# A change to a kernel

A Trainium2 kernel in raw Bass. Each change is traced through the code before it is run; then its result is given, and at the end why.

## The inputs

From the reference program:

~~~python
kernel_name = 'mk_flamingo_gated_d2_seqx_r8_3b70f5'
~~~

The reference program's inputs, by name, type and shape:

~~~text
x: float32 [32, 128, 128]
ctx_1024: float32 [32, 128, 128]
g_xattn: float32 [2]
g_ffn: float32 [2]
L0_xattn_ifgate_w: float32 [16, 384]
L0_xattn_ifgate_b: float32 [16]
L0_xattn_outnorm_w: float32 [128]
L0_ffn_W1: float32 [512, 128]
L0_ffn_b1: float32 [512]
L0_ffn_W2: float32 [128, 512]
L0_ffn_b2: float32 [128]
L1_ffn_gate_weight: float32 [8, 128]
L1_ffn_w1: float32 [8, 512, 128]
L1_ffn_b1: float32 [8, 512]
L1_ffn_w2: float32 [8, 128, 512]
L1_ffn_b2: float32 [8, 128]
~~~

## The kernel

This version passes the check below. Parts that the changes do not touch are left out, as marked.

~~~python
from contextlib import ExitStack
import concourse.bass as bass
import concourse.mybir as mybir
F32 = mybir.dt.float32
BF16 = mybir.dt.bfloat16
I32 = mybir.dt.int32
U32 = mybir.dt.uint32
ALU = mybir.AluOpType
ACT = mybir.ActivationFunctionType
AX = mybir.AxisListType.X
P = 128
B = 32
D = 128
NH, DH = 8, 16
HID = 512
NC = HID // P
E = 8
G4 = B // 4
TOK = B * P
KTH = 4 * 128 * 6
MAGIC = 12582912.0
BIG = 1e30
LN_EPS, NORM_EPS, BACKEND_EPS = 1e-5, 1e-6, 5e-5
GATE_CAP = 15.0
VW = DH + 1
# ... lines 26 to 30 left out
def program(nc, x, ctx_, g_x, g_f, if_w, if_b, on_w, a_w1, a_b1, a_w2, a_b2, gate_w, m_w1, m_b1, m_w2, m_b2, out):
    with ExitStack() as stack:
        def sb(name, shape, dt=F32):
            return stack.enter_context(nc.sbuf_tensor(name, shape, dt))
        def sem(name):
            return stack.enter_context(nc.semaphore(name))
        def dram(name, shape, dt):
            return nc.dram_tensor(name, shape, dt)
        xs = sb("xs", [P, B, D])
        cs = sb("cs", [P, B, D])
        xn_w1 = sb("xn_w1", [P, B * D])
        kT_w2 = sb("kT_w2", [P, B * D])
        A = sb("A", [P, 16384])
        Bm = sb("Bm", [P, 14848])
        slab = sb("slab", [P, 2048])
        slab2 = sb("slab2", [P, 512])
        PS = stack.enter_context(nc.psum_tensor("PS", [P, 8, 512], F32))
        xn = xn_w1[:].rearrange("p (b d) -> p b d", b=B)
        kT = kT_w2
        qT = A[:, 0:4096]
        bmask = A[:, 8192:10240].bitcast(BF16).rearrange("p (k h t) -> p k h t", k=4, h=NH)
        av = A[:, 10240:12288].rearrange("p (w g t) -> p w g t", w=2, g=G4)
        av_res = A[:, 12288:14336].rearrange("p (w g t) -> p w g t", w=2, g=G4)
        av_cut = A[:, 14336:15360].bitcast(BF16).rearrange("p (w g t) -> p w g t", w=2, g=G4)
        av_part = A[:, 15360:16384].bitcast(BF16).rearrange("p (w g t) -> p w g t", w=2, g=G4)
        vaug = Bm[:, 0:4352].rearrange("p (b w) -> p b w", b=B)
        oall = Bm[:, 4352:8704].rearrange("p (b w) -> p b w", b=B)
# ... lines 58 to 64 stand in the diff
        xqT = Bm[:, 10240:12288].bitcast(BF16)
        xT2 = Bm[:, 0:1024].rearrange("p (s t) -> p s t", s=2)
        xTsq = Bm[:, 1024:2048].rearrange("p (s t) -> p s t", s=2)
        dsq = Bm[:, 2048:6144].rearrange("p (b j) -> p b j", b=B)
        dist = Bm[:, 6144:10240].rearrange("p (b j) -> p b j", b=B)
        dring = A[:, 0:8192].rearrange("p (s r j) -> p s r j", s=2, r=RC)
        kb = A[:, 8192:16384].bitcast(BF16).rearrange("p (i j) -> p i j", i=P)
        rring = Bm[:, 0:2 * (RC + 1) * RW].rearrange("p (s r j) -> p s r j", s=2, r=RC + 1)
        o0 = 2 * (RC + 1) * RW
        r9 = Bm[:, o0:o0 + 9 * RW].rearrange("p (r j) -> p r j", r=9)
        o0 += 9 * RW
        ch_m = Bm[:, o0:o0 + 1024].rearrange("p (r j) -> p r j", r=8)
        ch_g = Bm[:, o0 + 1024:o0 + 2048].rearrange("p (r j) -> p r j", r=8)
# ... lines 78 to 95 left out
        identb = sb("identb", [P, P], BF16)
# ... lines 97 to 102 left out
        hidx = sb("hidx", [P, 8], I32)
        hidf = sb("hidf", [P, 8])
        pm = sb("pm", [P, 16])
# ... lines 106 to 111 stand in the diff
        ifb_b = sb("ifb_b", [P, 16])
        onw_b = sb("onw_b", [P, D])
        tgr = sb("tgr", [P, 4])
        tg = sb("tg", [P, 4])
        ab1_n = Bm[0:NC, 9088:9216]
        ab2_b = sb("ab2_b", [P, D])
        gw_n = Bm[0:E, 9216:9344]
        mb1_n = Bm[0:E * NC, 9344:9472]
        b2blk = sb("b2blk", [32, 4, D])
# ... lines 121 to 126 left out
        expnm = sb("expnm", [P, B, NH])
        fin = slab[:, 1280:2048].rearrange("p (k m) -> p k m", k=3)
        kslot = slab2[:, 256:512].rearrange("p (s t) -> p s t", s=2)
        qslot = slab[:, 0:512].rearrange("p (s r t) -> p s r t", s=2, r=2)
# ... lines 131 to 140 stand in the diff
        ee = sb("ee", [B, P + 4])
        rowm = sb("rowm", [B, P])
        pathm = Bm[:, 4096:8192].rearrange("p (b j) -> p b j", b=B)
        hmm = sb("hmm", [P, 2, B])
        selw = A[:, 16000:16384].bitcast(BF16).rearrange("p (k n) -> p k n", k=3)
        eT = sb("eT", [P, 2, B])
        aa_tmp = Bm[:, 10752:14848].rearrange("p (b d) -> p b d", b=B)
        wraw = slab[:, 0:1024].rearrange("p (s c) -> p s c", s=2)
        wcp = slab[:, 1024:2048].rearrange("p (s c) -> p s c", s=2)
        lg = A[:, 15360:15616].rearrange("p (b e) -> p b e", b=B)
        gts = A[:, 15616:15872].rearrange("p (b e) -> p b e", b=B)
        gtT = A[0:32, 15872:16128].rearrange("p (s t) -> p s t", s=2)
# ... lines 153 to 156 left out
        ykept = Bm[:, 0:4096].rearrange("p (e c) -> p e c", e=E)
        gbias = Bm[:, 4096:8192]
# ... lines 159 to 161 left out
        S = {n: sem(n) for n in (
            "pool_step", "dve_step", "act_step",
            "consts_made", "small_in", "b2_in", "small_turned", "small_kept", "tg_in_ready", "tg_ready",
            "csq_done", "bn_done", "ln_sqrt", "ln_done", "q_turned", "c_turned", "q_kept", "k_kept",
# ... lines 166 to 172 stand in the diff
            "x3T_turned", "x3T_kept", "dsum_done", "dsq_ready", "dist_ready", "d_out", "row_done",
            "r_out", "r9_in", "left_ready", "k_made", "k_cut", "k_out", "k_in",
            "track_done", "e_turned", "e_kept", "path_ready", "expanded", "expanded_added",
# ... lines 176 to 183 left out
        def bank(n, a=0, b=512):
            return PS[:, n, a:b]
        def bankb(n):
            return PS[:, n, 0:256].bitcast(BF16)
        def g4(ap, g):
            return ap[:, 4 * g:4 * g + 4]
        def four(ap):
# ... lines 191 to 196 stand in the diff
            if n < E:
                dst, src = four(wraw[:, n % 2, :]), m_w1[n].rearrange("(c p) d -> p c d", c=NC)
            else:
                dst, src = wraw[:, n % 2, :], m_w2[n - E]
            pool.dma_start(dst, src).then_inc(raw_in[n % 2], 16)
        def steps_out(sp, c):
            sp.wait_ge(S["k_cut"], c + 1)
            for q in range(4):
                sp.dma_start(k_dram[:, RC * c + 8 * q:RC * c + 8 * q + 8], ch_d[32 * q:32 * q + 32]).then_inc(S["k_out"], 16)
            sp.wait_ge(S["k_out"], 64 * (c + 1))
            sp.dma_start(kb[0:B, RC * c:RC * c + RC], k_dram[:, RC * c:RC * c + RC]).then_inc(S["k_in"], 16)
        def back_steps(dve, link, c):
# ... lines 209 to 220 left out
            dve.tensor_tensor(ch_d[:, :, 1:P], ch_s[:, :, 1:P], ch_s[:, :, 0:P - 1], ALU.subtract).then_inc(S["k_cut"], 1)
        block = stack.enter_context(nc.Block())
        @block.sync
        def _(sp):
            small = [(ifw_n, if_w), (ifb_b[:], if_b.partition_broadcast(P)),
                     (onw_b[:], on_w.partition_broadcast(P)),
# ... lines 227 to 229 left out
            for c in range(4):
                sp.dma_start(xs[:, 8 * c:8 * c + 8], x[8 * c:8 * c + 8].rearrange("b t d -> t b d")).then_inc(x_in[c], 16)
                sp.dma_start(cs[:, 8 * c:8 * c + 8], ctx_[8 * c:8 * c + 8].rearrange("b t d -> t b d")).then_inc(ctx_in[c], 16)
                if c == 0:
                    for dst, src in small:
                        sp.dma_start(dst, src).then_inc(S["small_in"], 16)
# ... lines 236 to 242 stand in the diff
                sp.wait_ge(S["dist_ready"], g + 1)
                sp.dma_start(d_dram[4 * g:4 * g + 4].rearrange("b i j -> i b j"), g4(dist, g)).then_inc(S["d_out"], 16)
            sp.wait_ge(S["d_out"], 16 * G4)
            for c in range(2):
                sp.dma_start(dring[0:B, c], d_dram[:, RC * c:RC * c + RC]).then_inc(d_in[c], 16)
            for c in range(NRC):
                sp.wait_ge(S["row_done"], RC * (c + 1))
                lo = 0 if c == 0 else 1
                sp.dma_start(r_dram[:, RC * c + lo:RC * c + RC + 1], rring[0:B, c % 2, lo:RC + 1]).then_inc(S["r_out"], 16)
                if c + 2 < NRC:
                    sp.dma_start(dring[0:B, c % 2], d_dram[:, RC * (c + 2):RC * (c + 3)]).then_inc(d_in[c % 2], 16)
                sp.wait_ge(S["r_out"], 16 * (c + 1))
                if c >= 1:
                    sp.wait_ge(S["left_ready"], c)
                for q in range(4):
                    rows = r_dram[:, RC * c + 8 * q:RC * c + 8 * q + 9]
                    sp.dma_start(r9[32 * q:32 * q + 32], rows).then_inc(S["r9_in"], 16)
# ... lines 260 to 262 left out
            for blk in range(2):
                sp.wait_ge(S["bias_added"], blk + 1)
                sp.dma_start(out[4 * blk:4 * blk + 4].rearrange("b t d -> t b d"), g4(xs, blk)).then_inc(S["stored"], 16)
            with sp.Fori(2, G4) as blk:
                sp.wait_ge(S["y_added"], blk * E + (E + 2))
                sp.dma_start(out[bass.ds(blk * 4, 4)].rearrange("b t d -> t b d"),
                             xs[:, bass.ds(blk * 4, 4)]).then_inc(S["stored"], 16)
            sp.wait_ge(S["stored"], 16 * G4)
        @block.gpsimd
        def _(pool):
            steps = [0]
            def link(ins):
                steps[0] += 1
                ins.then_inc(S["pool_step"], 1)
                pool.wait_ge(S["pool_step"], steps[0])
            pool.sem_inc(S["h_low_even"], 2)
            pool.memset(identf[:], 0.0)
            pool.memset(identb[:], 0.0)
            pool.memset(tri[:], 1.0)
            pool.memset(neg[:], 0.0)
            pool.memset(ones[:], 1.0)
# ... lines 284 to 289 stand in the diff
            pool.affine_select(out=identb[:], in_=identb[:], compare_op=ALU.not_equal, fill=1.0, base=0, pattern=line, channel_multiplier=-1)
            pool.affine_select(out=tri[:], in_=tri[:], compare_op=ALU.is_ge, fill=0.0, base=0, pattern=line, channel_multiplier=-1)
            pool.affine_select(out=neg[:], in_=neg[:], compare_op=ALU.is_ge, fill=-BIG, base=0, pattern=line, channel_multiplier=-1).then_inc(S["consts_made"], 1)
            for c in range(4):
                pool.wait_ge(ctx_in[c], 16)
            v4 = vaug.rearrange("p b (h w) -> p (b h) w", h=NH)
# ... lines 296 to 306 stand in the diff
            pool.wait_ge(S["dsum_done"], G4)
            for n in range(2 * E):
                wh, wl = (w1h, w1l) if n < E else (w2h, w2l)
# ... lines 310 to 312 left out
                src = four(wcp[:, n % 2, :])
                link(pool.tensor_scalar(wh[:, n % E], src, 1.0, 0.0, ALU.mult, ALU.add))
                pool.tensor_tensor(wl[:, n % E], src, wh[:, n % E], ALU.subtract).then_inc(S["w_split"], 1)
# ... lines 316 to 333 left out
        def _(act):
            steps = [0]
            def link(ins):
                steps[0] += 1
                ins.then_inc(S["act_step"], 1)
                act.wait_ge(S["act_step"], steps[0])
            def ln(n):
                for h in range(2):
                    act.wait_ge(S["bn_done"], 2 * n + h + 1)
                    act.activation(lnt[:, 5, 16 * h:16 * h + 16], lnt[:, 4, 16 * h:16 * h + 16], ACT.Sqrt, bias=cst[:, 0:1]).then_inc(S["ln_sqrt"], 1)
            act.sem_inc(S["exp_done"], 2)
            act.sem_inc(S["o_kept"], 2)
# ... lines 346 to 350 left out
            act.activation(aa_tmp, cs[:], ACT.Square).then_inc(S["csq_done"], 1)
            ln(0)
            for g in range(G4):
                act.wait_ge(S["c_turned"], g + 1)
                act.activation(kT[:, 512 * g:512 * g + 512], bank(2 + g % 2), ACT.Copy).then_inc(S["k_kept"], 1)
            act.wait_ge(S["gates_biased"], 1)
            act.activation(pre, pre, ACT.Tanh, scale=1.0 / GATE_CAP).then_inc(S["gates_capped"], 1)
            act.wait_ge(S["gates_capped"], 1)
            link(act.activation(nlf, pre[:, :, NH:2 * NH], ACT.Exp, scale=-GATE_CAP))
# ... lines 360 to 365 stand in the diff
                    o = 2 * VW * (m % 2)
                    own = PS[:, 6 + m % 2, o:o + 4 * 7 * VW].rearrange("p (j w) -> p j w", j=4)[:, :, 0:VW]
                    act.activation(oall[:, bass.ds(g * 4 + m // 2, 1), 4 * VW * (m % 2):4 * VW * (m % 2) + 4 * VW]
                                   .rearrange("p b (j w) -> p (b j) w", j=4), own, ACT.Copy).then_inc(S["o_kept"], 1)
                for k in range(4):
                    for half in range(2):
                        u = g * 8 + (2 * k + half)
                        act.wait_ge(S["ld_ready"], u + 1)
                        act.wait_ge(S["prod_done"], u + 1)
                        act.activation(decay[:, half, :], bank(half), ACT.Exp).then_inc(S["exp_done"], 1)
# ... lines 376 to 398 stand in the diff
                for c in range(NC):
                    act.wait_ge(S["ffn1_done"], NC * nb + c + 1)
                    act.activation(hid[:, c, 512 * nb:512 * nb + 512], bank(2 + c), ACT.Gelu, scale=qs[:, 12:13],
                                   bias=small_t[:, 80 + c:81 + c]).then_inc(S["gelu_done"], 1)
            act.wait_ge(S["scale_ready"], 3)
            for nb in range(G4):
                v = hid[:, :, 512 * nb:512 * nb + 512]
                act.activation(v, v, ACT.Identity, scale=qs[:, 16:17], bias=cst[:, 2:3]).then_inc(S["h_scaled"], 1)
            ln(2)
            for g in range(G4 + 1):
                if g < G4:
# ... lines 410 to 413 left out
                    act.activation(xTsq[:, g % 2, :], bank(g % 2), ACT.Square).then_inc(S["x3T_kept"], 1)
                if g >= 1:
                    act.wait_ge(S["dsq_ready"], g)
                    act.activation(g4(dist, g - 1), g4(dsq, g - 1), ACT.Sqrt).then_inc(S["dist_ready"], 1)
            for n in range(2 * E):
# ... lines 419 to 421 left out
                act.activation(wcp[:, n % 2, :], bank(4 + n % 2), ACT.Copy).then_inc(S["raw_kept"], 1)
            ln(3)
            for g in range(G4):
# ... lines 425 to 428 left out
                act.activation(x4f[:, g % 2, :], bank(g % 2), ACT.Copy).then_inc(S["x4_kept"], 1)
            def gelu(blk, e):
                for c in range(NC):
# ... lines 432 to 434 left out
                    act.activation(hf[:, c, :], bank(c), ACT.Gelu_apprx_tanh, bias=b1).then_inc(S["h_gelu"], 1)
            def keep_y(e):
                act.wait_ge(S["y_ready"], e + 3)
                act.activation(ykept[:, e, :], bank(4 + e % 2), ACT.Copy).then_inc(S["y_added"], 1)
# ... lines 439 to 444 left out
            for e in range(1, E + 2):
                if e - 1 < G4:
                    act.wait_ge(S["gt_turned"], e)
                    act.activation(gtT[:, (e - 1) % 2, :], PS[0:32, 6, 0:P], ACT.Copy).then_inc(S["gt_kept"], 1)
                if e >= 2:
                    act.wait_ge(S["gb_done"], e - 1)
                    act.activation(gbias[:, 512 * (e - 2):512 * (e - 1)], bank(7), ACT.Copy).then_inc(S["gb_kept"], 1)
                if e < E:
                    gelu(1, e)
            with act.Fori(2, G4) as blk:
# ... lines 455 to 457 left out
        def _(dve):
            steps = [0]
            def link(ins):
                steps[0] += 1
                ins.then_inc(S["dve_step"], 1)
# ... lines 463 to 492 stand in the diff
                ts(gq[0:2, 2:4], identf[0:2, 0:2], gq[0:2, 0:1], None, ALU.mult).then_inc(S["mm_global"], 1)
                dve.wait_ge(S["mm_spread"], n + 1)
                link(dve.tensor_copy(mm[:, 2:4], bank(7, P, P + 2)))
            def affine(o):
                q = lambda k: qs[:, o + k:o + k + 1]
                link(dve.tensor_tensor(q(0), mm[:, 2:3], mm[:, 3:4], ALU.add))
                link(ts(q(1), q(0), 1.0 / 255.0, 1e-8, ALU.mult, ALU.max))
                link(dve.reciprocal(q(0), q(1)))
                link(ts(q(2), q(0), mm[:, 3:4], MAGIC, ALU.mult, ALU.add))
                link(ts(q(2), q(2), MAGIC, -128.0, ALU.subtract, ALU.add))
                link(ts(q(2), q(2), -128.0, 127.0, ALU.max, ALU.min))
                ts(q(3), q(2), -1.0, MAGIC + 127.0, ALU.mult, ALU.add)
                link(ts(q(2), q(2), -1.0, MAGIC - 128.0, ALU.mult, ALU.add))
            dve.sem_inc(S["prod_done"], 2)
# ... lines 507 to 513 stand in the diff
            ts(pidx[:, 1:2], pidx[:, 0:1], 3, 3, ALU.logical_shift_right, ALU.bitwise_and)
            ts(pidx[:, 2:3], pidx[:, 0:1], 4, 1, ALU.logical_shift_right, ALU.bitwise_and)
            ts(pidx[:, 3:4], pidx[:, 0:1], 7, None, ALU.bitwise_and)
            link(ts(pidx[:, 4:5], pidx[:, 0:1], 5, None, ALU.logical_shift_right))
            ts(pm[:, 0:1], pidx[:, 2:3], 0.0, None, ALU.is_equal)
            ts(pm[:, 1:2], pidx[:, 2:3], 1.0, None, ALU.is_equal)
            ts(pm[:, 2:3], pidx[:, 1:2], 1.0, -1.0, ALU.is_ge, ALU.mult)
            ts(pm[:, 3:4], pidx[:, 1:2], 2.0, -1.0, ALU.is_ge, ALU.mult)
            ts(pm[:, 4:5], pidx[:, 1:2], 3.0, None, ALU.is_lt)
            dve.tensor_copy(pm[:, 5:6], pidx[:, 3:4])
            for k in range(4):
                ts(pm[:, 6 + k:7 + k], pidx[:, 4:5], float(k), None, ALU.is_equal)
# ... lines 526 to 528 left out
            for k in range(4):
                ts(selb[:, k, :], ones[:], pm[:, 6 + k:7 + k], None, ALU.mult)
                ins = ts(bmask[:, k], last(hpos[:], P), pm[:, 6 + k:7 + k], None, ALU.mult)
# ... lines 532 to 537 left out
            ln(0, xs, xn, x_here)
            dve.wait_ge(S["small_turned"], 1)
            link(dve.tensor_copy(small_t[:, 0:92], bank(6, 0, 92)))
            dve.tensor_tensor(wkv[:], small_t[:, 16:32], small_t[:, 32:48], ALU.add).then_inc(S["small_kept"], 1)
            for g in range(G4):
                dve.wait_ge(S["q_turned"], g + 1)
# ... lines 544 to 551 stand in the diff
            link(dve.scalar_tensor_tensor(out=a_tok, in0=pre[:, :, 0:NH], scalar=GATE_CAP, in1=csum, op0=ALU.mult, op1=ALU.add))
            arep = A[:, 12288:13312].rearrange("p (b r h) -> p b r h", b=B, r=4)
            dve.tensor_copy(arep, a_tok.unsqueeze(2).to_broadcast([P, B, 4, NH])).then_inc(S["a_ready"], 1)
            for j in range(2):
# ... lines 556 to 561 left out
            for j in range(2):
                dve.wait_ge(S["m_turned"], j + 1)
                mtok = bank(2 + j).rearrange("p (b r h) -> p b r h", b=16, r=4)[:, :, 0, :]
                ins = dve.tensor_tensor(expnm[:, 16 * j:16 * j + 16, :], ncs[:, 16 * j:16 * j + 16, :], mtok, ALU.subtract)
# ... lines 566 to 570 left out
            link(dve.scalar_tensor_tensor(out=fl(av_res), in0=fl(av_cut), scalar=pm[:, 2:3], in1=fl(av), op0=ALU.mult, op1=ALU.add))
            link(dve.tensor_copy(fl(av_cut), fl(av_res)))
            link(dve.scalar_tensor_tensor(out=fl(av_res), in0=fl(av_cut), scalar=pm[:, 3:4], in1=fl(av_res), op0=ALU.mult, op1=ALU.add))
            link(ts(fl(av_part), fl(av_res), pm[:, 4:5], None, ALU.mult))
# ... lines 575 to 639 stand in the diff
                link(ts(v, v, qs[:, affine_x + 2:affine_x + 3], qs[:, affine_x + 3:affine_x + 4], ALU.max, ALU.min))
                ts(xq[:, 1024 * c:1024 * c + 1024], v, MAGIC, None, ALU.subtract).then_inc(S["xq_ready"], 1)
            for nb in range(G4):
                dve.wait_ge(S["gelu_done"], NC * (nb + 1))
                v = hid[:, :, 512 * nb:512 * nb + 512]
                dve.tensor_reduce(hmm[:, 0, NC * nb:NC * nb + NC], v, AX, ALU.max)
                ins = dve.tensor_reduce(hmm[:, 1, NC * nb:NC * nb + NC], v, AX, ALU.min)
            link(ins)
            dve.tensor_reduce(mm[:, 0:1], hmm[:, 0, :], AX, ALU.max)
            link(dve.tensor_reduce(mm[:, 4:5], hmm[:, 1, :], AX, ALU.min))
            ts(mm[:, 1:2], mm[:, 4:5], -1.0, None, ALU.mult).then_inc(S["mm_ready"], 1)
            spread(2)
# ... lines 652 to 655 left out
            dve.tensor_copy(qs[:, 16:17], qs[:, affine_h:affine_h + 1]).then_inc(S["scale_ready"], 1)
            def add2(nb):
                dve.wait_ge(S["ffn2_done"], nb + 1)
                dve.scalar_tensor_tensor(out=g4(xs, nb), in0=four(bank(nb % 2)), scalar=qs[:, 13:14], in1=g4(xs, nb),
                                         op0=ALU.mult, op1=ALU.add).then_inc(S["ffn2_added"], 1)
            dve.wait_ge(S["b2_added"], 1)
            for nb in range(G4):
# ... lines 663 to 665 left out
                ts(hq[:, :, 512 * nb:512 * nb + 512], v, MAGIC, None, ALU.subtract).then_inc(S["hq_ready"], 1)
# ... lines 667 to 710 left out
            for g in range(G4):
                dve.wait_ge(S["expanded"], g + 1)
                dve.scalar_tensor_tensor(out=g4(xs, g), in0=four(bank(1 + g % 2)), scalar=tg[:, 1:2], in1=g4(xs, g),
                                         op0=ALU.mult, op1=ALU.add).then_inc(S["expanded_added"], 1)
            dve.wait_ge(S["expanded_added"], G4)
            ln(3, xs, x4)
            for g in range(G4):
# ... lines 718 to 720 left out
                dve.tensor_tensor(x4l[:, w], x4f[:, g % 2, :], x4h[:, w], ALU.subtract).then_inc(S["x4_split"], 1)
# ... lines 722 to 758 left out
            def parts(blk, e):
                for c in range(NC):
# ... lines 761 to 769 left out
                    if not (isinstance(blk, int) and blk == 0) and c % 2:
                        dve.wait_ge(S["h_high"], blk * (E * NC) + (e * NC + c + 1))
                        dve.tensor_tensor(hl[:, e % 2, c, :], hf[:, c, :], hh[:, e % 2, c, :], ALU.subtract).then_inc(S["h_low_odd"], 1)
            def gated_sum(blk, e):
                dve.wait_ge(S["y_ready"], blk * E + (e + 3))
                dve.wait_ge(S["y_added"], blk * E + (e + 2))
                for k in range(4):
                    row = xs[:].rearrange("p b d -> p (b d)")[:, bass.ds(blk * 512 + k * P, P)]
# ... lines 778 to 781 left out
            def late_sum(e):
                for k in range(4):
                    if e:
                        dve.wait_ge(S["late_added"], 4 * (e - 1) + k + 1)
                    dve.scalar_tensor_tensor(out=xs[:, k, :], in0=ykept[:, e, P * k:P * k + P], scalar=gts[:, k, e:e + 1], in1=xs[:, k, :],
                                             op0=ALU.mult, op1=ALU.add).then_inc(S["late_added"], 1)
            def bias_sum(blk):
                rows = slice(512 * blk, 512 * blk + 512) if isinstance(blk, int) else bass.ds(blk * 512, 512)
                row = xs[:].rearrange("p b d -> p (b d)")[:, rows]
# ... lines 791 to 826 left out
        def _(pe):
            def spread(n):
                pe.wait_ge(S["mm_ready"], n + 1)
                pe.transpose(PS[0:2, 7, 0:P], mm[:, 0:2], identf[:]).then_inc(S["mm_turned"], 1)
                pe.wait_ge(S["mm_global"], n + 1)
                pe.matmul(bank(7, P, P + 2), ones[0:2, :], gq[0:2, 2:4], start=True, stop=True).then_inc(S["mm_spread"], 1)
            pe.sem_inc(S["sc_ready"], 4)
            pe.sem_inc(S["av_done"], 2)
# ... lines 835 to 842 left out
            for g in range(G4):
# ... lines 844 to 850 left out
                pe.wait_ge(S["ln_done"], g + 1)
                if g >= 2:
                    pe.wait_ge(S["q_kept"], g - 1)
                for k in range(4):
                    ins = pe.transpose(bank(g % 2, P * k, P * k + P), xn[:, 4 * g + k, :], identf[:])
                ins.then_inc(S["q_turned"], 1)
            pe.wait_ge(S["small_kept"], 1)
            for g in range(G4):
                pe.wait_ge(S["q_kept"], g + 1)
                pe.wait_ge(S["k_kept"], g + 1)
                for b in range(4 * g, 4 * g + 4):
                    o = bank(4, 16 * b, 16 * b + 16)
                    w = slice(P * b, P * b + P)
# ... lines 864 to 869 stand in the diff
            for j in range(2):
                for g in range(4):
                    ins = pe.transpose(bank(j, P * g, P * g + P), A[:, 12288 + P * (4 * j + g):12288 + P * (4 * j + g + 1)], identf[:])
# ... lines 873 to 881 left out
            with pe.Fori(0, G4) as g:
                def weigh(k, half):
                    u = g * 8 + (2 * k + half)
                    pe.wait_ge(S["prod_done"], u + 3)
                    pe.wait_ge(S["o_kept"], u + 1)
# ... lines 887 to 889 left out
                    ins.then_inc(S["av_done"], 1)
                for k in range(4):
                    for half in range(2):
                        u = g * 8 + (2 * k + half)
                        pe.wait_ge(S["exp_done"], u + 1)
# ... lines 895 to 898 left out
                        pe.matmul(bank(half), identb[:], rep(neg[:], 4), start=False, stop=True).then_inc(S["ld_ready"], 1)
                        pe.wait_ge(S["prod_done"], u + 1)
                        if half == 0:
                            pe.wait_ge(S["kslot_ready"], g * 4 + (k + 1))
                            pe.wait_ge(S["qslot_ready"], g * 4 + (k + 1))
                        for jj in range(2):
                            r = slice(64 * half + 32 * jj, 64 * half + 32 * jj + 32)
                            ins = pe.matmul(PS[:, 2 + 2 * half + jj, 0:256], kslot[r, k % 2, :], qslot[r, k % 2],
                                            start=True, stop=True)
                        ins.then_inc(S["sc_ready"], 1)
                        if half == 1:
                            weigh(k, 0)
# ... lines 911 to 926 stand in the diff
                    pe.wait_ge(S["xqT_kept"], nb - 1)
                for k in range(4):
                    b = 4 * nb + k
                    ins = pe.transpose(bankb(nb % 2)[:, P * k:P * k + P], xq[:, P * b:P * b + P], identb[:])
                ins.then_inc(S["xq_turned"], 1)
                pe.wait_ge(S["xqT_kept"], nb + 1)
                pe.wait_ge(S["wq_kept"], 2)
# ... lines 934 to 937 left out
            spread(2)
# ... lines 939 to 948 left out
            for g in range(G4 + 1):
                if g < G4:
                    pe.wait_ge(S["ln_done"], 2 * G4 + g + 1)
# ... lines 952 to 986 left out
            for g in range(G4 + 1):
                if g < G4:
                    pe.wait_ge(S["ln_done"], 3 * G4 + g + 1)
# ... lines 990 to 1026 left out
            def gated_bias(e):
                if e - 1 < G4:
                    if e >= 2:
                        pe.wait_ge(S["gt_kept"], e - 1)
                    pe.transpose(PS[0:32, 6, 0:P], gts[:, 4 * e - 4:4 * e, :].rearrange("p b e -> p (b e)"), identf[:]).then_inc(S["gt_turned"], 1)
# ... lines 1032 to 1082 left out
~~~

## The check

Each version is built for the chip and then run in the instruction-level simulator with its race detector on. The run must end, and the outputs must be finite and agree with the reference within bounds. A version can fail by a data race, a semaphore race, a deadlock, NaN or inf, wrong values, a read of memory that it has not written, or a refusal by the build. The simulator fills memory that was never written with NaN and refuses most reads of bytes that still belong to an earlier tile. The race detector takes semaphore waits and drains, with what follows from them, as order. Queue order serves between TensorE's matmuls and transposes, except in the row-tile case below; on another engine it does not order a compute instruction's write after an earlier compute instruction's read, whatever the distance. It also counts as data races, when nothing orders them, two engines on one PSUM bank and 32-partition quadrant, reads included; two matmuls from different row tiles of one tiling mode into one bank and quadrant; and two Pool instructions in which different Q7 cores both read or both write the same 16 partitions, the cores being counted from each operand's start partition. A wait on an engine's compute instruction covers its earlier compute instructions. Most reads of SBUF or PSUM bytes last written under another tensor's name are refused, padding included.

## Change 1, to the kernel above

~~~diff
--- before.py
+++ after.py
@@ -58,7 +58,7 @@
         decay = Bm[:, 8704:9728].rearrange("p (s c) -> p s c", s=2)
         smat = Bm[:, 9728:10752].rearrange("p (s c) -> p s c", s=2)
         mblk = Bm[:, 10752:14848].bitcast(BF16).rearrange("p (g h t) -> p g h t", g=G4, h=NH)
-        osq = A[:, 0:4096]
+        osq = A[:, 4096:8192]
         hid = A[:, 0:16384].rearrange("p (c t) -> p c t", c=NC)
         hq = Bm[:, 0:8192].bitcast(BF16).rearrange("p (c t) -> p c t", c=NC)
         xq = Bm[:, 8192:10240].bitcast(BF16)
@@ -106,6 +106,7 @@
         hneg = sb("hneg", [P, 8])
         hpos = sb("hpos", [P, 8])
         cst = sb("cst", [P, 8])
+        mhalf = sb("mhalf", [P, 32])
         bns = sb("bns", [P, B, 6])
         lnt = sb("lnt", [P, 8, B])
         ifw_n = Bm[0:16, 8704:9088]
@@ -131,10 +132,10 @@
         mm = sb("mm", [P, 24])
         gq = sb("gq", [2, 8])
         qs = sb("qs", [P, 40])
-        wtmp = Bm[:, 12288:13312]
-        w1n = Bm[:, 13312:13824]
-        w2n = Bm[:, 13824:14336]
-        wqb = Bm[:, 14336:14848].bitcast(BF16)
+        w1n = xn_w1[:, 0:512]
+        w2n = xn_w1[:, 512:1024]
+        wtmp = xn_w1[:, 1024:2048]
+        wqb = xn_w1[:, 3584:4096].bitcast(BF16)
         w1q = slab2[:, 0:256].bitcast(BF16)
         w2q = slab2[:, 256:512].bitcast(BF16).rearrange("p (c d) -> p c d", c=NC)
         aa = sb("aa", [P, B])
@@ -166,7 +167,7 @@
             "gates_summed", "gates_biased", "gates_capped", "nlf_ready", "cumsum_done", "a_ready", "a_turned",
             "m_ready", "m_turned", "m_tok_ready", "expnm_ready", "parts_ready", "mblk_ready", "vaug_ready",
             "kslot_ready", "qslot_ready", "ld_ready", "sc_ready", "exp_done", "prod_done", "av_done", "o_kept",
-            "osq_done", "osum_done", "osqrt_done",
+            "gain_ready", "norm_step", "onto_step", "osq_done", "osum_done", "x2_ready",
             "mm_ready", "mm_turned", "mm_global", "mm_spread", "scale_ready", "x_scaled", "xq_ready",
             "xq_turned", "xqT_kept", "aw_in", "w_scaled", "wq_ready", "wq_turned", "wq_kept",
             "ffn1_done", "gelu_done", "h_scaled", "hq_ready", "b2_added", "ffn2_done", "ffn2_added",
@@ -191,6 +192,8 @@
             return ap.rearrange("p (k t) -> p k t", k=4)
         def rep(ap, n):
             return ap.unsqueeze(1).to_broadcast([ap.shape[0], n, ap.shape[1]])
+        def heads(m):
+            return oall[:, bass.ds(m * 4, 4), :].rearrange("p b (h w) -> p (b h) w", h=NH)
         def last(ap, n):
             return ap.unsqueeze(2).to_broadcast([ap.shape[0], ap.shape[1], n])
         def raw_load(pool, n):
@@ -236,7 +239,7 @@
             sp.wait_ge(S["consts_made"], 1)
             for k in range(4):
                 sp.dma_start(b2blk[8 * k:8 * k + 8, k, :], m_b2).then_inc(S["b2_in"], 16)
-            sp.wait_ge(S["av_done"], 2 * B + 2)
+            sp.wait_ge(S["q_turned"], G4)
             sp.dma_start(w1n.rearrange("p (c d) -> p c d", c=NC), a_w1.rearrange("(c p) d -> p c d", c=NC)).then_inc(S["aw_in"], 16)
             sp.dma_start(w2n, a_w2).then_inc(S["aw_in"], 16)
             for g in range(G4):
@@ -284,6 +287,7 @@
             pool.iota(pidx[:, 0:1], [[0, 1]], base=0, channel_multiplier=1)
             pool.iota(hidx[:], [[1, 8]], base=0, channel_multiplier=0)
             pool.iota(iota2[:], [[2, P]], base=0, channel_multiplier=0, allow_small_or_imprecise_dtypes=True)
+            pool.memset(mhalf[:], -0.5)
             link(pool.memset(b2blk[:], 0.0))
             line = [[1, P]]
             pool.affine_select(out=identf[:], in_=identf[:], compare_op=ALU.not_equal, fill=1.0, base=0, pattern=line, channel_multiplier=-1)
@@ -296,11 +300,40 @@
             pool.memset(v4[:, :, DH:VW], 1.0)
             pool.tensor_scalar(v4[:, :, 0:DH], cs[:].rearrange("p b (h w) -> p (b h) w", h=NH), 1.0, 0.0, ALU.mult, ALU.add).then_inc(S["vaug_ready"], 1)
             pool.wait_ge(S["k_kept"], G4)
-            with pool.Fori(0, G4) as g:
-                for k in range(4):
-                    pool.wait_ge(S["sc_ready"], g * 8 + (2 * k + 2))
-                    pool.tensor_copy(kslot[:, k % 2, :], kT[:, bass.ds(g * 512 + k * P, P)]).then_inc(S["kslot_ready"], 1)
+            pool.wait_ge(S["gain_ready"], 1)
+            def slot_keys(g, k):
+                pool.wait_ge(S["sc_ready"], g * 8 + (2 * k + 2))
+                pool.tensor_copy(kslot[:, k % 2, :], kT[:, bass.ds(g * 512 + k * P, P)]).then_inc(S["kslot_ready"], 1)
+            def squares(m):
+                pool.wait_ge(S["o_kept"], m * 8 + 10)
+                o3 = heads(m)[:, :, 0:DH]
+                pool.tensor_tensor(osq[:, bass.ds(m * 512, 512)].rearrange("p (m w) -> p m w", w=DH), o3, o3, ALU.mult).then_inc(S["osq_done"], 1)
+            def onto(m):
+                def chain(ins, i):
+                    ins.then_inc(S["onto_step"], 1)
+                    pool.wait_ge(S["onto_step"], m * 3 + i)
+                pool.wait_ge(S["osum_done"], m + 1)
+                t = osq[:, bass.ds(m * 512, 512)]
+                f = fin[:, 1, bass.ds(m * 32, 32)]
+                chain(pool.tensor_tensor(f, f, mhalf[:], ALU.pow), 1)
+                chain(pool.tensor_tensor(t.rearrange("p (m w) -> p m w", w=DH), heads(m)[:, :, 0:DH], last(f, DH), ALU.mult), 2)
+                t4 = four(t)
+                chain(pool.tensor_tensor(t4, t4, rep(onw_b[:], 4), ALU.mult), 3)
+                row = xs[:, bass.ds(m * 4, 4), :]
+                pool.tensor_tensor(row, row, t4, ALU.add).then_inc(S["x2_ready"], 1)
+            for g in range(G4):
+                slot_keys(g, 0)
+                slot_keys(g, 1)
+                if g:
+                    squares(g - 1)
+                slot_keys(g, 2)
+                if g:
+                    onto(g - 1)
+                slot_keys(g, 3)
+            squares(G4 - 1)
+            onto(G4 - 1)
             pool.wait_ge(S["scale_ready"], 2)
+            pool.wait_ge(S["ln_done"], 2 * G4)
             pool.tensor_tensor(xs[:], xs[:], rep(ab2_b[:], B), ALU.add).then_inc(S["b2_added"], 1)
             raw_load(pool, 0)
             raw_load(pool, 1)
@@ -360,6 +393,9 @@
             act.activation(nlf, nlf, ACT.Ln, bias=cst[:, 3:4]).then_inc(S["nlf_ready"], 1)
             act.wait_ge(S["m_tok_ready"], 1)
             act.activation(expnm[:], expnm[:], ACT.Exp).then_inc(S["expnm_ready"], 1)
+            act.wait_ge(S["scale_ready"], 1)
+            act.activation(wtmp[:, 0:HID], w1n, ACT.Identity, scale=qs[:, 2:3], bias=cst[:, 2:3])
+            act.activation(wtmp[:, HID:2 * HID], w2n, ACT.Identity, scale=qs[:, 3:4], bias=cst[:, 2:3]).then_inc(S["w_scaled"], 1)
             with act.Fori(0, G4) as g:
                 def keep(m):
                     act.wait_ge(S["av_done"], g * 8 + (m + 3))
@@ -376,23 +412,16 @@
                         if 2 * k + half:
                             keep(2 * k + half - 1)
                 keep(7)
-            act.wait_ge(S["o_kept"], 2 * B + 2)
-            o3 = oall.rearrange("p b (h w) -> p (b h) w", h=NH)
-            act.activation(osq.rearrange("p (m w) -> p m w", w=DH), o3[:, :, 0:DH], ACT.Square).then_inc(S["osq_done"], 1)
-            act.wait_ge(S["osum_done"], 1)
-            act.activation(fin[:, 1, :], fin[:, 1, :], ACT.Sqrt, bias=cst[:, 1:2], scale=1.0 / DH).then_inc(S["osqrt_done"], 1)
             ln(1)
-            act.wait_ge(S["scale_ready"], 1)
-            act.activation(wtmp[:, 0:HID], w1n, ACT.Identity, scale=qs[:, 2:3], bias=cst[:, 2:3])
-            act.activation(wtmp[:, HID:2 * HID], w2n, ACT.Identity, scale=qs[:, 3:4], bias=cst[:, 2:3]).then_inc(S["w_scaled"], 1)
             act.wait_ge(S["scale_ready"], 2)
             for c in range(4):
+                act.wait_ge(S["ln_done"], G4 + 2 * c + 2)
                 v = xn[:, 8 * c:8 * c + 8]
                 act.activation(v, v, ACT.Identity, scale=qs[:, 8:9], bias=cst[:, 2:3]).then_inc(S["x_scaled"], 1)
             for n in range(2):
                 act.wait_ge(S["wq_turned"], n + 1)
                 dst = w1q if n == 0 else w2q.rearrange("p c d -> p (c d)")
-                act.activation(dst, bankb(6 + n), ACT.Copy).then_inc(S["wq_kept"], 1)
+                act.activation(dst, bankb(5 + n), ACT.Copy).then_inc(S["wq_kept"], 1)
             for nb in range(G4):
                 act.wait_ge(S["xq_turned"], nb + 1)
                 act.activation(xqT[:, 512 * nb:512 * nb + 512], bankb(nb % 2), ACT.Copy).then_inc(S["xqT_kept"], 1)
@@ -463,30 +492,36 @@
                 dve.wait_ge(S["dve_step"], steps[0])
             def ts(out, a, s1, s2, op0, op1=ALU.bypass):
                 return dve.tensor_scalar(out, a, s1, s2, op0, op1)
-            def ln(n, src, dst, stats_ready=None):
+            def ln_stats(n, h):
+                w = slice(16 * h, 16 * h + 16)
+                t = lambda k: lnt[:, k, w]
+                dve.tensor_tensor(t(0), bns[:, w, 1], bns[:, w, 4], ALU.add)
+                dve.tensor_tensor(t(1), bns[:, w, 1], bns[:, w, 4], ALU.subtract)
+                link(dve.tensor_tensor(t(2), bns[:, w, 2], bns[:, w, 5], ALU.add))
+                ts(t(3), t(0), 0.5, None, ALU.mult)
+                link(dve.tensor_tensor(t(6), t(1), t(1), ALU.mult))
+                link(ts(t(6), t(6), 0.25, None, ALU.mult))
+                dve.scalar_tensor_tensor(out=t(4), in0=t(2), scalar=1.0 / D, in1=t(6), op0=ALU.mult, op1=ALU.add).then_inc(S["bn_done"], 1)
+            def ln_scales(n, h):
+                w = slice(16 * h, 16 * h + 16)
+                dve.wait_ge(S["ln_sqrt"], 2 * n + h + 1)
+                link(dve.reciprocal(lnt[:, 7, w], lnt[:, 5, w]))
+            def ln_apply(h, src, dst):
+                for b in range(16 * h, 16 * h + 16):
+                    ins = ts(dst[:, b, :], src[:, b, :], lnt[:, 3, b:b + 1], lnt[:, 7, b:b + 1], ALU.subtract, ALU.mult)
+                    if b % 4 == 3:
+                        ins.then_inc(S["ln_done"], 1)
+            def ln(n, src, dst, src_ready=None):
                 for h in range(2):
-                    w = slice(16 * h, 16 * h + 16)
                     for b in range(16 * h, 16 * h + 16):
-                        if stats_ready is not None:
-                            stats_ready(b)
+                        if src_ready is not None:
+                            src_ready(b)
                         ins = dve.bn_stats(bns[:, b, :], src[:, b, :])
                     link(ins)
-                    t = lambda k: lnt[:, k, w]
-                    dve.tensor_tensor(t(0), bns[:, w, 1], bns[:, w, 4], ALU.add)
-                    dve.tensor_tensor(t(1), bns[:, w, 1], bns[:, w, 4], ALU.subtract)
-                    link(dve.tensor_tensor(t(2), bns[:, w, 2], bns[:, w, 5], ALU.add))
-                    ts(t(3), t(0), 0.5, None, ALU.mult)
-                    link(dve.tensor_tensor(t(6), t(1), t(1), ALU.mult))
-                    link(ts(t(6), t(6), 0.25, None, ALU.mult))
-                    dve.scalar_tensor_tensor(out=t(4), in0=t(2), scalar=1.0 / D, in1=t(6), op0=ALU.mult, op1=ALU.add).then_inc(S["bn_done"], 1)
+                    ln_stats(n, h)
                 for h in range(2):
-                    w = slice(16 * h, 16 * h + 16)
-                    dve.wait_ge(S["ln_sqrt"], 2 * n + h + 1)
-                    link(dve.reciprocal(lnt[:, 7, w], lnt[:, 5, w]))
-                    for b in range(16 * h, 16 * h + 16):
-                        ins = ts(dst[:, b, :], src[:, b, :], lnt[:, 3, b:b + 1], lnt[:, 7, b:b + 1], ALU.subtract, ALU.mult)
-                        if b % 4 == 3:
-                            ins.then_inc(S["ln_done"], 1)
+                    ln_scales(n, h)
+                    ln_apply(h, src, dst)
             def spread(n):
                 dve.wait_ge(S["mm_turned"], n + 1)
                 link(dve.tensor_reduce(gq[0:2, 0:1], PS[0:2, 7, 0:P], AX, ALU.max))
@@ -507,7 +542,6 @@
             dve.sem_inc(S["y_added"], 2)
             dve.sem_inc(S["h_low_odd"], 2)
             dve.memset(cst[:, 0:1], LN_EPS)
-            dve.memset(cst[:, 1:2], NORM_EPS)
             dve.memset(cst[:, 2:3], MAGIC)
             dve.memset(cst[:, 3:4], 1.0)
             dve.wait_ge(S["consts_made"], 1)
@@ -544,8 +578,15 @@
                 dve.tensor_copy(qT[:, 512 * g:512 * g + 512], bank(g % 2)).then_inc(S["q_kept"], 1)
             dve.wait_ge(S["csq_done"], 1)
             dve.tensor_reduce(aa[:], aa_tmp, AX, ALU.add)
+            dve.wait_ge(S["aw_in"], 32)
+            dve.scalar_tensor_tensor(out=wtmp[:, 0:HID], in0=w1n, scalar=-1.0, in1=w1n, op0=ALU.mult, op1=ALU.max)
+            link(dve.scalar_tensor_tensor(out=wtmp[:, HID:2 * HID], in0=w2n, scalar=-1.0, in1=w2n, op0=ALU.mult, op1=ALU.max))
+            dve.tensor_reduce(mm[:, 0:2], wtmp.rearrange("p (w c) -> p w c", w=2), AX, ALU.max).then_inc(S["mm_ready"], 1)
             dve.wait_ge(S["gates_summed"], 1)
             dve.tensor_tensor(pre, bank(4).rearrange("p (b w) -> p b w", b=B), rep(ifb_b[:], B), ALU.add).then_inc(S["gates_biased"], 1)
+            spread(0)
+            link(ts(qs[:, 0:2], mm[:, 2:4], 1.0 / 127.0, 1e-8, ALU.mult, ALU.max))
+            dve.reciprocal(qs[:, 2:4], qs[:, 0:2]).then_inc(S["scale_ready"], 1)
             dve.wait_ge(S["cumsum_done"], 1)
             csum = bank(5, 0, B * NH).rearrange("p (b h) -> p b h", b=B)
             dve.tensor_copy(ncs, csum)
@@ -575,65 +616,91 @@
             for h in range(NH):
                 ins = ts(mblk[:, :, h, :], av_part[:, 1], hneg[:, h:h + 1], None, ALU.mult)
             ins.then_inc(S["mblk_ready"], 1)
-            with dve.Fori(0, G4) as g:
+            def weights_of(g, k, half):
+                u = g * 8 + (2 * k + half)
+                dve.wait_ge(S["exp_done"], u + 3)
+                dve.wait_ge(S["sc_ready"], u + 5)
+                dve.wait_ge(S["av_done"], u + 1)
+                dve.tensor_tensor(smat[:, half, :].rearrange("p (j c) -> p j c", j=2),
+                                  decay[:, half, :].rearrange("p (j c) -> p j c", j=2),
+                                  PS[:, 2 + 2 * half:4 + 2 * half, 0:256], ALU.mult).then_inc(S["prod_done"], 1)
+            def slot_queries(g, k):
+                dve.wait_ge(S["sc_ready"], g * 8 + (2 * k + 2))
+                for r in range(2):
+                    ins = ts(qslot[:, k % 2, r], qT[:, bass.ds(g * 512 + k * P, P)], pm[:, r:r + 1], None, ALU.mult)
+                ins.then_inc(S["qslot_ready"], 1)
+            def divisors(m):
+                f = lambda k: fin[:, k, bass.ds(m * 32, 32)]
+                dve.wait_ge(S["o_kept"], m * 8 + 10)
+                s3 = heads(m)[:, :, DH:VW]
+                chain(dve.scalar_tensor_tensor(out=f(0).unsqueeze(2), in0=s3, scalar=-1.0, in1=s3, op0=ALU.mult, op1=ALU.max), m, 1)
+                chain(dve.scalar_tensor_tensor(out=f(0), in0=f(0), scalar=4 * BACKEND_EPS,
+                                              in1=expnm[:].rearrange("p b h -> p (b h)")[:, bass.ds(m * 32, 32)],
+                                              op0=ALU.add, op1=ALU.max), m, 2)
+                dve.scalar_tensor_tensor(out=f(2), in0=f(0), scalar=NORM_EPS, in1=f(0), op0=ALU.mult, op1=ALU.mult)
+            def mean_squares(m):
+                f = lambda k: fin[:, k, bass.ds(m * 32, 32)]
+                dve.wait_ge(S["osq_done"], m + 1)
+                chain(dve.tensor_reduce(f(1), osq[:, bass.ds(m * 512, 512)].rearrange("p (m w) -> p m w", w=DH), AX, ALU.add), m, 3)
+                dve.scalar_tensor_tensor(out=f(1), in0=f(1), scalar=1.0 / DH, in1=f(2), op0=ALU.mult, op1=ALU.add).then_inc(S["osum_done"], 1)
+            def x_stats(m):
+                dve.wait_ge(S["x2_ready"], m + 1)
+                row = xs[:, bass.ds(m * 4, 4), :]
                 for k in range(4):
-                    dve.wait_ge(S["sc_ready"], g * 8 + (2 * k + 2))
-                    for r in range(2):
-                        ins = ts(qslot[:, k % 2, r], qT[:, bass.ds(g * 512 + k * P, P)], pm[:, r:r + 1], None, ALU.mult)
-                    ins.then_inc(S["qslot_ready"], 1)
-                    for half in range(2):
-                        u = g * 8 + (2 * k + half)
-                        dve.wait_ge(S["exp_done"], u + 3)
-                        dve.wait_ge(S["sc_ready"], u + 5)
-                        dve.wait_ge(S["av_done"], u + 1)
-                        dve.tensor_tensor(smat[:, half, :].rearrange("p (j c) -> p j c", j=2),
-                                          decay[:, half, :].rearrange("p (j c) -> p j c", j=2),
-                                          PS[:, 2 + 2 * half:4 + 2 * half, 0:256], ALU.mult).then_inc(S["prod_done"], 1)
-            dve.wait_ge(S["o_kept"], 2 * B + 2)
-            o3 = oall.rearrange("p b (h w) -> p (b h) w", h=NH)
-            f = lambda k: fin[:, k, :]
-            fr = f(0).unsqueeze(2)
-            link(ts(fr, o3[:, :, DH:VW], 0.25, None, ALU.mult))
-            link(dve.scalar_tensor_tensor(out=f(0), in0=f(0), scalar=-1.0, in1=f(0), op0=ALU.mult, op1=ALU.max))
-            dve.wait_ge(S["expnm_ready"], 1)
-            link(dve.tensor_tensor(f(0), f(0), expnm[:].rearrange("p b h -> p (b h)"), ALU.max))
-            link(ts(f(0), f(0), BACKEND_EPS, None, ALU.add))
-            link(dve.reciprocal(f(2), f(0)))
-            link(ts(f(0), f(2), 0.25, None, ALU.mult))
-            dve.wait_ge(S["osq_done"], 1)
-            dve.tensor_reduce(f(1), osq.rearrange("p (m w) -> p m w", w=DH), AX, ALU.add)
-            link(dve.tensor_tensor(f(2), f(0), f(0), ALU.mult))
-            dve.tensor_tensor(f(1), f(1), f(2), ALU.mult).then_inc(S["osum_done"], 1)
+                    dve.bn_stats(bns[:].rearrange("p b s -> p (b s)")[:, bass.ds(m * 24 + 6 * k, 6)],
+                                 xs[:].rearrange("p b d -> p (b d)")[:, bass.ds(m * 512 + P * k, P)])
+                dve.tensor_reduce(hmm[:, 0, bass.ds(m * 4, 4)], row, AX, ALU.max)
+                return dve.tensor_reduce(hmm[:, 1, bass.ds(m * 4, 4)], row, AX, ALU.min)
+            def chain(ins, m, i):
+                ins.then_inc(S["norm_step"], 1)
+                dve.wait_ge(S["norm_step"], m * 4 + i)
             dve.wait_ge(S["tg_ready"], 1)
             ts(onw_b[:], onw_b[:], 1.0, tg[:, 0:1], ALU.add, ALU.mult)
-            dve.wait_ge(S["osqrt_done"], 1)
-            link(dve.reciprocal(f(2), f(1)))
-            link(dve.tensor_tensor(f(0), f(0), f(2), ALU.mult))
-            link(dve.tensor_tensor(osq.rearrange("p (m w) -> p m w", w=DH), o3[:, :, 0:DH], last(f(0), DH), ALU.mult))
-            o4 = osq.rearrange("p (b d) -> p b d", b=B)
-            link(dve.tensor_tensor(o4, o4, rep(onw_b[:], B), ALU.mult))
-            link(dve.tensor_tensor(xs[:], xs[:], o4, ALU.add))
-            ln(1, xs, xn)
-            dve.wait_ge(S["aw_in"], 32)
-            dve.scalar_tensor_tensor(out=wtmp[:, 0:HID], in0=w1n, scalar=-1.0, in1=w1n, op0=ALU.mult, op1=ALU.max)
-            link(dve.scalar_tensor_tensor(out=wtmp[:, HID:2 * HID], in0=w2n, scalar=-1.0, in1=w2n, op0=ALU.mult, op1=ALU.max))
-            dve.tensor_reduce(mm[:, 0:2], wtmp.rearrange("p (w c) -> p w c", w=2), AX, ALU.max).then_inc(S["mm_ready"], 1)
-            spread(0)
-            link(ts(qs[:, 0:2], mm[:, 2:4], 1.0 / 127.0, 1e-8, ALU.mult, ALU.max))
-            dve.reciprocal(qs[:, 2:4], qs[:, 0:2]).then_inc(S["scale_ready"], 1)
-            dve.wait_ge(S["ln_done"], 2 * G4)
-            dve.tensor_reduce(mm[:, 0:1], xn_w1[:], AX, ALU.max)
-            link(dve.tensor_reduce(mm[:, 4:5], xn_w1[:], AX, ALU.min))
-            ts(mm[:, 1:2], mm[:, 4:5], -1.0, None, ALU.mult).then_inc(S["mm_ready"], 1)
-            dve.wait_ge(S["w_scaled"], 1)
-            link(ts(wtmp, wtmp, MAGIC - 127.0, MAGIC + 127.0, ALU.max, ALU.min))
-            ts(wqb, wtmp, MAGIC, None, ALU.subtract).then_inc(S["wq_ready"], 1)
+            dve.wait_ge(S["expnm_ready"], 1)
+            ts(expnm[:], expnm[:], 4.0, 4 * BACKEND_EPS, ALU.mult, ALU.add).then_inc(S["gain_ready"], 1)
+            dve.wait_ge(S["gain_ready"], 1)
+            for k in range(4):
+                slot_queries(0, k)
+                weights_of(0, k, 0)
+                weights_of(0, k, 1)
+                if k == 1:
+                    dve.wait_ge(S["w_scaled"], 1)
+                    link(ts(wtmp, wtmp, MAGIC - 127.0, MAGIC + 127.0, ALU.max, ALU.min))
+                    ts(wqb, wtmp, MAGIC, None, ALU.subtract).then_inc(S["wq_ready"], 1)
+            with dve.Fori(1, G4) as g:
+                slot_queries(g, 0)
+                weights_of(g, 0, 0)
+                weights_of(g, 0, 1)
+                divisors(g - 1)
+                slot_queries(g, 1)
+                weights_of(g, 1, 0)
+                mean_squares(g - 1)
+                weights_of(g, 1, 1)
+                for k in range(2, 4):
+                    slot_queries(g, k)
+                    weights_of(g, k, 0)
+                    weights_of(g, k, 1)
+                x_stats(g - 1).then_inc(S["norm_step"], 1)
+            divisors(G4 - 1)
+            mean_squares(G4 - 1)
+            ln_stats(1, 0)
+            link(x_stats(G4 - 1))
+            ln_stats(1, 1)
+            ln_scales(1, 0)
+            ln_scales(1, 1)
+            link(dve.tensor_tensor(hmm[:], hmm[:], rep(lnt[:, 3, :], 2), ALU.subtract))
+            link(dve.tensor_tensor(hmm[:], hmm[:], rep(lnt[:, 7, :], 2), ALU.mult))
+            link(ts(hmm[:, 1, :], hmm[:, 1, :], -1.0, None, ALU.mult))
+            dve.tensor_reduce(mm[:, 0:2], hmm[:], AX, ALU.max).then_inc(S["mm_ready"], 1)
+            ln_apply(0, xs, xn)
             spread(1)
             affine_x = 20
             affine(affine_x)
             dve.tensor_copy(qs[:, 8:9], qs[:, affine_x:affine_x + 1])
             link(dve.tensor_tensor(qs[:, 12:13], qs[:, affine_x + 1:affine_x + 2], qs[:, 0:1], ALU.mult))
             dve.tensor_tensor(ab2_b[:], ab2_b[:], tg[:, 2:3].to_broadcast([P, D]), ALU.mult).then_inc(S["scale_ready"], 1)
+            dve.wait_ge(S["wq_turned"], 2)
+            ln_apply(1, xs, xn)
             for c in range(4):
                 v = xn_w1[:, 1024 * c:1024 * c + 1024]
                 dve.wait_ge(S["x_scaled"], c + 1)
@@ -864,6 +931,7 @@
                     pe.matmul(o, qT[:, w], small_t[:, 0:16], start=True, stop=False)
                     ins = pe.matmul(o, kT[:, w], wkv[:], start=False, stop=True)
             ins.then_inc(S["gates_summed"], 1)
+            spread(0)
             pe.wait_ge(S["nlf_ready"], 1)
             pe.matmul(bank(5, 0, B * NH), tri[:], nlf.rearrange("p b h -> p (b h)"), start=True, stop=True).then_inc(S["cumsum_done"], 1)
             pe.wait_ge(S["a_ready"], 1)
@@ -911,16 +979,14 @@
                         elif k:
                             weigh(k - 1, 1)
                 weigh(3, 1)
-            spread(0)
             pe.wait_ge(S["wq_ready"], 1)
-            spread(1)
+            pe.wait_ge(S["o_kept"], 2 * B + 2)
             for n in range(2):
-                if n == 1:
-                    pe.wait_ge(S["scale_ready"], 2)
                 for c in range(NC):
                     w = slice(HID * n + P * c, HID * n + P * c + P)
-                    ins = pe.transpose(bankb(6 + n)[:, P * c:P * c + P], wqb[:, w], identb[:])
+                    ins = pe.transpose(bankb(5 + n)[:, P * c:P * c + P], wqb[:, w], identb[:])
                 ins.then_inc(S["wq_turned"], 1)
+            spread(1)
             for nb in range(G4):
                 pe.wait_ge(S["xq_ready"], nb // 2 + 1)
                 if nb >= 2:
~~~

### Trace

1. Hunks in order.
 - `osq` moves to A[4096:8192]. `mhalf` [P,32] is new.
 - `w1n`, `w2n`, `wtmp` and `wqb` move into `xn_w1` at 0:512, 512:1024, 1024:2048 and 3584:4096.
 - Semaphores `gain_ready`, `norm_step`, `onto_step` and `x2_ready` come, `osqrt_done` goes. `heads(m)` is new.
 - SP loads weights after `q_turned` 8.
 - Pool: memset of `mhalf`; the loop is unrolled with `squares` and `onto`; `ln_done` 16 is awaited before the bias add.
 - ACT: weight scaling goes before attention; Square and Sqrt go; `x_scaled` waits on `ln_done`; `wq_kept` reads banks 5 and 6.
 - DVE: `ln` is split; the cst[1:2] memset goes; weight absmax and `spread(0)` go early; `divisors`, `mean_squares` and `x_stats` enter a Fori(1, G4); max/min come from `hmm`.
 - PE: `spread(0)` goes early; weight transposes use banks 5 and 6, before `spread(1)`.

2. Weights in `xn_w1`. Does the DMA overwrite a live xn? PE's transposes of xn end in `q_turned`, 8 in all, and SP waits for 8. DVE writes `wtmp` after `aw_in` 32, which follows from that. ACT reads `w1n` after `scale_ready` 1, which DVE increments after its own `aw_in` wait and after its reduce of `wtmp`. DVE clamps `wtmp` after `w_scaled` 1. `wqb` (batches 28..31) is read by PE; `ln_apply(1)` writes those columns only after `wq_turned` 2. `ln_apply(0)` writes 0:2048, over w1n, w2n and wtmp: ACT's reads ended by `w_scaled`, and DVE's read of `wtmp` into `wqb` is covered by later `norm_step` and `dve_step` waits. Closed.

3. `spread(0)`. DVE increments `mm_ready` before waiting for `gates_summed`; PE increments `gates_summed` and then waits `mm_ready` 1. SP's loads need only `q_turned`, which PE issues before the gates. No cycle. Bank 7 is first used by attention in `weigh`, behind `prod_done`, later than DVE's bank 7 reads.

4. ACT before its loop: `scale_ready` 1 comes from DVE before the cumsum part, while ACT reaches this wait after `m_tok_ready`, which DVE issues later still. Satisfied.

5. Deadlock across the loop, middle trip g=3. DVE does slots and units 24 and 25, then `divisors(2)` waits `o_kept` 2*8+10=26, which is the initial 2 plus 24 units. Unit 23 is weighed at the end of PE's trip 2 and kept by ACT's `keep(7)`, neither needing more from DVE. Pool does `slot_keys(3,0)` and `(3,1)`, the latter waiting `sc_ready` 28 (initial 4 plus 24), then `squares(2)` on `o_kept` 26. DVE's `mean_squares(2)` after unit 26 waits `osq_done` 3; unit 26 needs kslot 14, already given. Pool's `slot_keys(3,2)` waits `sc_ready` 30, units 24 and 25. `onto(2)` waits `osum_done` 3, then `slot_keys(3,3)`. DVE waits `x2_ready` 3 only after unit 31, which needs `slot_keys(3,3)`; that stands after `onto(2)`, so both arrive. After the loop: `divisors(7)` waits `o_kept` 66=2+64. No cycle.

6. `norm_step` counts. Trips g=1..7 give four each: three from `chain`, one from `x_stats`. Trip m waits 4m+1, 4m+2 and 4m+3. For m=1 the wait for 5 needs the fourth increment of m=0 as well. After the loop 28 stand, and m=7 waits 29, 30 and 31. `f(2)` has no increment, but the next chained reduce is waited on, and a wait on an engine's compute instruction covers its earlier compute instructions. `onto_step`: 3m+1..3m+3, only Pool increments. Closed.

7. Does Pool race on `osq` and `fin`? `squares(m)` writes slice m; DVE reads it after `osq_done`; `onto(m)` overwrites it after `osum_done`, from DVE's instruction after the chained reduce. Each in-place step of `onto` is chained. `mhalf` is covered by the following `link` on the b2blk memset. All operands start at partition 0, so each Q7 core keeps its partitions. No Pool operand is in PSUM. `heads(m)` covers 4 batches by 136 = 32 heads of 17; slices of 512, 32 and 4 fit.

8. What else lives in A[4096:8192] or slab[1280:2048] during attention? Printed names do not overlap: qT ends at 4096, bmask begins at 8192, qslot ends at 512. Other aliases may be in left-out lines, as may those in `xn_w1`; no printed line shows a clash. `hid` is written only after FFN work that follows `x2_ready`.

9. Arithmetic. Old: D=max(|s|/4, e)+eps, and the result is o/(4D)/sqrt(mean/(16D²)+n). This equals o/sqrt(mean+n·(4D)²). New: `expnm` becomes 4e+4eps, f0=max(|s|+4eps, that)=4D, f2=f0·n·f0, f1=sum/16+f2, then power −0.5. Equal and positive. The Trainium skill does not say whether Pool supports `ALU.pow`; the exponent is a plain fp32 tensor, so no shape or memory objection appears.

10. `onw_b` and `expnm` are modified by DVE before `gain_ready`; Pool waits it before `onto`. Pool's first write to xs follows all ln(0) reads by the same wait. `ln_apply` reads xs after `x2_ready` 8; Pool's bias add waits `ln_done` 16, so it comes after.

11. LayerNorm 1. `bns` offset m*24+6k matches [b, 6]. `ln_stats(1,0)` takes batches 0..15, written in trips m=0..3 and covered. `x_stats(7)` is linked before `ln_stats(1,1)`. Max and min per token normalised by (v−mean)·rstd with rstd positive is monotone; `hmm[:,1]` is negated, and the reduce of [P,2,32] gives mm[0:2]. `bn_done` reaches 4 as ACT's ln(1) expects. cst[:,1:2] has no printed reader left.

12. PSUM tail. PE writes banks 5 and 6 after `o_kept` 66. Bank 6's ACT reads are done; bank 5's last DVE read is behind `prod_done` 66, waited in the last `weigh`. `spread(1)` takes bank 7, also kept. ACT reads 5 and 6 before `wq_kept` 2, which PE awaits before FFN1 reuses banks 2..5. `ln_apply(1)` waits `wq_turned`, which no longer needs `scale_ready` 2; ACT's `x_scaled` waits `ln_done` 10, 12, 14 and 16. No cycle. w2q overlies kslot, written only after attention.

13. Build. `mhalf` adds 128 bytes; the total cannot be formed because many `sb` lines are left out. Net three semaphores more. Indices from `g - 1` in Fori are affine like the existing ones.

14. Weighing: no fault is met. The riskiest new access is Pool rewriting `osq` and `xs` inside attention, closed by `pool.wait_ge(S["osum_done"], m + 1)` and `dve.wait_ge(S["x2_ready"], m + 1)`. Remaining doubt lies in hidden aliases, the Pool power operation and space. The forecast is a pass.

Verdict before the run: it passes the check (chance of passing: 80 in 100).

### Result

The version passed the check.

## Why change 1 passed

A near version failed with a data race:

~~~text
RaceCondition: Single-core race (core 0)
WRITE(xs) without proper synchronization with prior op READ(xs) which is DVE instruction #428, but this WRITE is only synchronized with DVE instructions through #427.
Prior Instruction I-2033 : DVE TensorScalarPtr wait:S[wq_turned]>=2 out=[dt.float32@xn_w1_set+2048:[[4096, 128], [1, 128]]] in=[dt.float32@xs_set+2048:[[4096, 128], [1, 128]], dt.float32@lnt_set+112:[[256, 128], [1, 1]], dt.float32@lnt_set+240:[[256, 128], [1, 1]]] op0=AluOpType.subtract reverse0=False op1=AluOpType.mult reverse1=False apply_transpose=False is_tensor_scalar_addr=False is_scalar_tensor_tensor=False is_tensor_tensor_scan=False negate_second_output=False 
[cut]
~~~

From that version to this one:

~~~diff
--- before.py
+++ after.py
@@ -322,16 +322,17 @@
                 row = xs[:, bass.ds(m * 4, 4), :]
                 pool.tensor_tensor(row, row, t4, ALU.add).then_inc(S["x2_ready"], 1)
-            for k in range(4):
-                slot_keys(0, k)
-            with pool.Fori(1, G4) as g:
+            for g in range(G4):
                 slot_keys(g, 0)
                 slot_keys(g, 1)
-                squares(g - 1)
+                if g:
+                    squares(g - 1)
                 slot_keys(g, 2)
-                onto(g - 1)
+                if g:
+                    onto(g - 1)
                 slot_keys(g, 3)
             squares(G4 - 1)
             onto(G4 - 1)
             pool.wait_ge(S["scale_ready"], 2)
+            pool.wait_ge(S["ln_done"], 2 * G4)
             pool.tensor_tensor(xs[:], xs[:], rep(ab2_b[:], B), ALU.add).then_inc(S["b2_added"], 1)
             raw_load(pool, 0)
~~~

The easiest place to break was Pool's bias add into `xs`, `pool.tensor_tensor(xs[:], xs[:], rep(ab2_b[:], B), ALU.add)`. Before the change, DVE passed `dve.wait_ge(S["ln_done"], 2 * G4)` before it raised `scale_ready` to 2, so that value covered every LayerNorm 1 read of `xs`.

The change raises it between `ln_apply(0, xs, xn)` and `ln_apply(1, xs, xn)`. Batches 16 to 31 are still to be read.

The added `pool.wait_ge(S["ln_done"], 2 * G4)` restores the order. `ln(0)` gives 8 increments and LayerNorm 1 gives 8 more, so 16 includes the last read.

The near version lacks that line. Its message names the DVE read at `xs_set+2048`, which is 16 * 128, with `lnt_set+112` (3 * 32 + 16), `lnt_set+240` (7 * 32 + 16) and `wait:S[wq_turned]>=2`. That is the first instruction of `ln_apply(1, xs, xn)`. In the code the instruction just before it is the one that raises `scale_ready` to 2, which is #427. The bias add is the write to `xs` that waits on that value, so it is the write "only synchronized with DVE instructions through #427".

The deciding rule comes from the message and the stated check: a write needs a wait that covers the other engine's earlier read. The same hunk unrolls Pool's loop; no message ties that to a fault, and its effect alone is not run.

The trace in hindsight. The forecast was right. Step 10 decided it: "Pool's bias add waits `ln_done` 16, so it comes after" is the order that the near version lacked. Step 14 ranked the rewriting of `osq` and `xs` inside attention as the riskiest access; the near run failed instead at the bias add that step 10 had closed. Steps 8, 9 and 13 left doubts about aliases in left-out lines, Pool's `ALU.pow` and space; the pass settles these for the build and the simulator, not for the chip. Step 4 leaned on the place of `m_tok_ready`, whose line is left out.

To carry over. When a change moves a semaphore increment ahead of part of the reads it used to cover, list every other engine's write released by that value. Check that each one that overwrites bytes of a moved read waits on a count that includes the last moved read of those bytes.
